# A change to a kernel

A Trainium2 kernel in raw Bass. Each change is traced through the code before it is run; then its result is given, and at the end why.

## The inputs

The reference program's inputs, by name, type and shape:

~~~text
x: float32 [128, 128, 256]
adj: int32 [128, 128, 128]
L0_gnn_weight: float32 [3, 256, 256]
L0_gnn_w_ih: float32 [768, 256]
L0_gnn_w_hh: float32 [768, 256]
L0_gnn_b_ih: float32 [768]
L0_gnn_b_hh: float32 [768]
L1_gnn_W: float32 [256, 256]
L1_gnn_a: float32 [1, 512]
~~~

## The kernel

This version passes the check below. Parts that the changes do not touch are left out, as marked.

~~~python
from contextlib import ExitStack
import concourse.bass as bass
from concourse import mybir
F32 = mybir.dt.float32
F32R = mybir.dt.float32r
F16 = mybir.dt.float16
I32 = mybir.dt.int32
ALU = mybir.AluOpType
ACT = mybir.ActivationFunctionType
AX_X = mybir.AxisListType.X
P = 128
D = 256
KC = D // P
GROUP = 4
T = GROUP * P
LAYERS = 3
GATES = 3 * KC
ALPHA = 0.2
EPS = 1e-5
MASKED = -1e30
HSCALE = 2048.0
STEPS = ("hn0", "r0", "in0", "z0", "hn1", "r1", "in1", "z1")
SIDE = {
    (0, 0): [("residual", 1, 0, -1), ("update", 1, 2, 1, -1)],
    (0, 1): [("first_transpose", 1, 0, 0)],
    (0, 2): [("neighbours", 1, 0, 0, 0)],
    (0, 3): [("residual", 1, 1, -1)],
    (0, 4): [("first_transpose", 1, 1, 0), ("update", 0, 0, 0, 0)],
    (0, 5): [("neighbours", 1, 0, 1, 0)],
    (0, 6): [("att_transpose", 0, 0, -1), ("stats_att", 1, -1)],
    (0, 7): [("att_transpose", 0, 1, -1)],
    (1, 0): [("update", 0, 0, 1, 0), ("apply_att", 1, -1)],
    (1, 1): [("transpose", 0, 1, 0, 0), ("project", 0, 0, -1)],
    (1, 2): [("split_state", 0, 1, 0, 0)],
    (1, 3): [("transpose", 0, 1, 1, 0), ("project", 0, 1, -1)],
    (1, 4): [("update", 1, 0, 0, 0), ("neighbours", 0, 1, 0, 0)],
    (1, 5): [("split_state", 0, 1, 1, 0), ("project", 0, 2, -1)],
    (1, 6): [("neighbours", 0, 1, 1, 0)],
    (1, 7): [("project", 0, 3, -1)],
    (2, 0): [("update", 1, 0, 1, 0), ("att_transpose", 1, 0, -1)],
    (2, 1): [("transpose", 1, 1, 0, 0), ("scores", 0, -1)],
    (2, 2): [("split_state", 1, 1, 0, 0)],
    (2, 3): [("att_transpose", 1, 1, -1), ("softmax", 0, -1)],
    (2, 4): [("update", 0, 1, 0, 0), ("split_state", 1, 1, 1, 0), ("neighbours", 1, 1, 0, 0)],
    (2, 5): [("transpose", 1, 1, 1, 0), ("project", 1, 0, -1)],
    (2, 6): [("probs_transpose", 0, -1)],
    (2, 7): [("neighbours", 1, 1, 1, 0)],
    (3, 0): [("update", 0, 1, 1, 0)],
    (3, 1): [("transpose", 0, 2, 0, 0), ("project", 1, 1, -1)],
    (3, 2): [("split_state", 0, 2, 0, 0)],
    (3, 3): [("transpose", 0, 2, 1, 0), ("project", 1, 2, -1)],
    (3, 4): [("update", 1, 1, 0, 0), ("neighbours", 0, 2, 0, 0)],
    (3, 5): [("split_state", 0, 2, 1, 0), ("project", 1, 3, -1)],
    (3, 6): [("neighbours", 0, 2, 1, 0)],
    (3, 7): [("attend", 0, 0, -1)],
    (4, 0): [("update", 1, 1, 1, 0), ("scores", 1, -1)],
    (4, 1): [("transpose", 1, 2, 0, 0), ("attend", 0, 1, -1)],
    (4, 2): [("split_state", 1, 2, 0, 0), ("softmax", 1, -1)],
    (4, 3): [("transpose", 1, 2, 1, 0), ("stats_gnn", 0, 1)],
    (4, 4): [("update", 0, 2, 0, 0), ("neighbours", 1, 2, 0, 0)],
    (4, 5): [("probs_transpose", 1, -1), ("split_state", 1, 2, 1, 0), ("apply_gnn", 0, 1)],
    (4, 6): [("neighbours", 1, 2, 1, 0), ("split_gnn", 0, 1)],
    (4, 7): [("attend", 1, 0, -1)],
    (5, 0): [("residual", 0, 0, 0), ("update", 0, 2, 1, 0)],
    (5, 1): [("first_transpose", 0, 0, 1), ("attend", 1, 1, -1)],
    (5, 2): [("neighbours", 0, 0, 0, 1), ("stats_gnn", 1, 1)],
    (5, 3): [("residual", 0, 1, 0)],
    (5, 4): [("first_transpose", 0, 1, 1), ("update", 1, 2, 0, 0)],
    (5, 5): [("neighbours", 0, 0, 1, 1), ("stats_att", 0, 0)],
    (5, 6): [("apply_gnn", 1, 1)],
    (5, 7): [("split_gnn", 1, 1), ("apply_att", 0, 0)],
}
SETUP_SIDE = {
    9: [("stats_gnn", 0)],
    17: [("stats_gnn", 1), ("apply_gnn", 0), ("split_gnn", 0)],
    21: [("first_transpose", 0, 0)],
    22: [("neighbours", 0, 0)],
    23: [("first_transpose", 0, 1)],
    24: [("neighbours", 0, 1)],
}
HEAD = [("apply_gnn", 1), ("split_gnn", 1)]
TAIL = [("residual", 1, 0), ("update", 1, 2, 1), ("residual", 1, 1), ("att_transpose", 0, 0), ("stats_att", 1),
        ("att_transpose", 0, 1), ("project", 0, 0), ("project", 0, 1), ("project", 0, 2), ("project", 0, 3),
        ("apply_att", 1), ("scores", 0), ("att_transpose", 1, 0), ("att_transpose", 1, 1), ("softmax", 0),
        ("project", 1, 0), ("project", 1, 1), ("project", 1, 2), ("project", 1, 3),
        ("probs_transpose", 0), ("scores", 1), ("softmax", 1), ("attend", 0, 0), ("attend", 0, 1), ("probs_transpose", 1),
        ("attend", 1, 0), ("attend", 1, 1)]
def per_group(p, a):
    return p * 2 + a + 1
def per_chunk(p, a, c):
    return p * 4 + 2 * a + c + 1
def per_graph(p, a, b):
    return p * 8 + 4 * a + b + 1
def per_gate(p, a, layer, c):
    return p * 12 + 4 * layer + 2 * a + c + 1
def per_later_layer(p, a, layer, c):
    return p * 8 + 4 * (layer - 1) + 2 * a + c + 1
def per_load(p):
    return p * 16 + 16
def wait_reached(engine, semaphore, count):
    if not (isinstance(count, int) and count < 1):
        engine.wait_ge(semaphore, count)
def graph_blocks(nc, x, adj, weight, w_ih, w_hh, b_ih, b_hh, att_w, att_a, out):
    graphs = x.shape[0]
    pairs = graphs // (2 * GROUP)
    assert x.shape[1:] == (P, D) and weight.shape[0] == LAYERS and graphs == pairs * 2 * GROUP
    ctx = ExitStack()
    with ctx:
        def sb(name, shape, dtype):
            return ctx.enter_context(nc.sbuf_tensor(name, shape, dtype))
        def sem(name):
            return ctx.enter_context(nc.semaphore(name))
        ident = sb("ident", [P, P], F32)
        wi_hi = sb("wi_hi", [P, LAYERS, KC, 3 * D], F32R)
        wi_lo = sb("wi_lo", [P, LAYERS, KC, 3 * D], F32R)
        wh_hi = sb("wh_hi", [P, KC, 3 * D], F32R)
        wh_lo = sb("wh_lo", [P, KC, 3 * D], F32R)
        wa_hi = sb("wa_hi", [P, KC, D + 2], F32R)
        wa_lo = sb("wa_lo", [P, KC, D + 2], F32R)
        bih = sb("bih", [P, GATES], F32)
        bhh = sb("bhh", [P, GATES], F32)
        b_rz = sb("b_rz", [P, 4], F32)
        b_hn = sb("b_hn", [P, KC], F32)
        consts = sb("consts", [P, 4, GROUP], F32)
        quarter, per_d, eps, minus_half = (consts[:, i, :] for i in range(4))
        def both(name, shape, dtype):
            return [sb(f"{name}{a}", shape, dtype) for a in range(2)]
# ... lines 128 to 138 left out
        def bank(name):
            return ctx.enter_context(nc.psum_tensor(name, [P, 512], F32))
        nb_bank, t_bank = bank("nb_bank"), bank("t_bank")
        KINDS = ("gnn", "att")
# ... lines 143 to 151 left out
        LN_STEPS = 10
        first_ht_hi_ready, nb_hi_ready = sem("first_ht_hi_ready"), sem("nb_hi_ready")
        first_ht_lo_ready, nb_lo_ready = sem("first_ht_lo_ready"), sem("nb_lo_ready")
        h_lo_ready, x1_ready = sem("h_lo_ready"), sem("x1_ready")
        nb_done, first_t_done = sem("nb_done"), sem("first_t_done")
# ... lines 157 to 159 left out
        def dram_group(view, index):
            return view[bass.ds(index, 1)].rearrange("n t b d -> (n t) b d")
        def exists(p):
            return not isinstance(p, int) or 0 <= p < pairs
        def load_gnn(sp, p, a):
            index = sp.snap(p * 2 + a)
            wait_reached(sp, relu_gnn_ready, per_group(p - 1, a))
            sp.dma_start(x_in[a][:], dram_group(x_v, index)).then_inc(x_in_loaded[a], 16)
            wait_reached(sp, adj_s_ready, per_group(p - 1, a))
            sp.dma_start(adj_in[a][:], dram_group(adj_v, index)).then_inc(adj_in_loaded[a], 16)
        def statistics(kind, source):
            for b in range(GROUP):
                last = nc.vector.bn_stats(stats[kind][:, b, :], source[:, b, :])
            last.then_inc(stats_ready[kind], 1)
        def stats_gnn(dve, p, a):
            dve.wait_ge(x_in_loaded[a], per_load(p))
            wait_reached(dve, ln_step["gnn"], (per_group(p, a) - 1) * LN_STEPS)
            statistics("gnn", x_in[a])
            dve.wait_ge(adj_in_loaded[a], per_load(p))
            wait_reached(dve, nb_done, per_gate(p - 1, a, 2, 1))
            nc.vector.tensor_scalar(adj_s[a][:], adj_in[a][:], 0.0, 1.0 / HSCALE, ALU.not_equal,
                                    ALU.mult).then_inc(adj_s_ready, 1)
        def split_gnn(dve, p, a):
            dve.wait_ge(first_h_hi_ready, per_group(p, a))
            for c in range(KC):
                last = nc.vector.scalar_tensor_tensor(h_lo[a][:, c], relu_gnn[:, :, c * P:(c + 1) * P], HSCALE,
                                                      h_hi[a][:, c], ALU.mult, ALU.subtract)
            last.then_inc(first_h_lo_ready, 1)
        def norm(kind, source, target, ready):
            rstd, shift = ln[kind][7], ln[kind][9]
            for b in range(GROUP):
                last = nc.scalar.activation(target[:, b, :], source[:, b, :], ACT.Relu,
                                            bias=shift[:, b:b + 1], scale=rstd[:, b:b + 1])
            last.then_inc(ready, 1)
        def apply_gnn(act, p, a):
            wait_reached(act, first_t_done, per_chunk(p, a, 0) - 1)
            wait_reached(act, first_h_lo_ready, per_group(p, a) - 1)
            act.wait_ge(ln_step["gnn"], per_group(p, a) * LN_STEPS)
            norm("gnn", x_in[a], relu_gnn, relu_gnn_ready)
            wait_reached(act, nb_done, per_gate(p - 1, a, 2, 1))
            act.wait_ge(relu_gnn_ready, per_group(p, a))
            for c in range(KC):
                last = nc.scalar.activation(h_hi[a][:, c], relu_gnn[:, :, c * P:(c + 1) * P], ACT.Copy,
                                            scale=HSCALE)
            last.then_inc(first_h_hi_ready, 1)
        def norm_factors(pool, kind, p, a, last_read):
            base = (per_group(p, a) - 1) * LN_STEPS
            st = stats[kind]
            total, gap, m2, gap2, gap2_4, m2_d, var, rstd, scaled, shift, var_eps = ln[kind]
            step = ln_step[kind]
            pool.wait_ge(stats_ready[kind], per_group(p, a))
            wait_reached(pool, last_read, per_group(p, a) - 1)
            nc.gpsimd.tensor_tensor(total, st[:, :, 1], st[:, :, 4], ALU.add).then_inc(step, 1)
            nc.gpsimd.tensor_tensor(gap, st[:, :, 1], st[:, :, 4], ALU.subtract).then_inc(step, 1)
            nc.gpsimd.tensor_tensor(m2, st[:, :, 2], st[:, :, 5], ALU.add).then_inc(step, 1)
            pool.wait_ge(step, base + 2)
            nc.gpsimd.tensor_tensor(scaled, total, minus_half, ALU.mult)
            nc.gpsimd.tensor_tensor(gap2, gap, gap, ALU.mult).then_inc(step, 1)
            pool.wait_ge(step, base + 3)
            nc.gpsimd.tensor_tensor(m2_d, m2, per_d, ALU.mult).then_inc(step, 1)
            pool.wait_ge(step, base + 4)
            nc.gpsimd.tensor_tensor(gap2_4, gap2, quarter, ALU.mult).then_inc(step, 1)
            pool.wait_ge(step, base + 6)
            nc.gpsimd.tensor_tensor(var, gap2_4, m2_d, ALU.add).then_inc(step, 1)
            pool.wait_ge(step, base + 7)
            nc.gpsimd.tensor_tensor(var_eps, var, eps, ALU.add).then_inc(step, 1)
            pool.wait_ge(step, base + 8)
            nc.gpsimd.tensor_tensor(rstd, var_eps, minus_half, ALU.pow).then_inc(step, 1)
            pool.wait_ge(step, base + 9)
            nc.gpsimd.tensor_tensor(shift, scaled, rstd, ALU.mult).then_inc(step, 1)
        def products(bank_ap, terms, start=True, stop=True):
            todo = [m for w_hi, w_lo, d_hi, d_lo in terms for m in ((w_hi, d_hi), (w_hi, d_lo), (w_lo, d_hi))]
            for i, (w, d) in enumerate(todo):
                last = nc.tensor.matmul(bank_ap, w, d, start=start and i == 0,
                                        stop=stop and i == len(todo) - 1)
            return last
        def group_transposes(source, blocks):
            for b in range(GROUP):
                last = nc.tensor.transpose(t_bank[:, b * P:(b + 1) * P], blocks(source, b), ident[:])
            return last
        def first_transpose_pe(pe, p, a, c):
            pe.wait_ge(relu_gnn_ready, per_group(p, a))
            wait_reached(pe, first_ht_lo_ready, per_chunk(p, a, c) - 1)
            wait_reached(pe, x1_ready, per_chunk(p - 1, a, c))
            group_transposes(relu_gnn, lambda s, b: s[:, b, c * P:(c + 1) * P]).then_inc(first_t_done, 1)
        def neighbours_pe(pe, p, a, layer, c):
            n = per_gate(p, a, layer, c)
            if layer == 0:
                pe.wait_ge(first_h_lo_ready, per_group(p, a))
                pe.wait_ge(adj_s_ready, per_group(p, a))
            else:
                pe.wait_ge(h_lo_ready, per_later_layer(p, a, layer, c))
            wait_reached(pe, nb_lo_ready, n - 1)
# ... lines 253 to 258 left out
        def first_transpose_act(act, p, a, c):
            act.wait_ge(first_t_done, per_chunk(p, a, c))
            nc.scalar.activation(ht[a][:, c, :], t_bank[:], ACT.Copy)
            nc.scalar.activation(ht_hi[0][a][:, c, :], t_bank[:], ACT.Copy).then_inc(first_ht_hi_ready, 1)
        def neighbours_act(act, p, a, layer, c):
            act.wait_ge(nb_done, per_gate(p, a, layer, c))
            nc.scalar.activation(nb_hi[a][:, c, :], nb_bank[:], ACT.Copy).then_inc(nb_hi_ready, 1)
        def low_part(lo, whole, hi, ready):
            nc.vector.tensor_tensor(lo, whole, hi.bitcast(F32), ALU.subtract).then_inc(ready, 1)
        def first_transpose_dve(dve, p, a, c):
            dve.wait_ge(first_ht_hi_ready, per_chunk(p, a, c))
            low_part(ht_lo[0][a][:, c, :], t_bank[:], ht_hi[0][a][:, c, :], first_ht_lo_ready)
        def neighbours_dve(dve, p, a, layer, c):
            dve.wait_ge(nb_hi_ready, per_gate(p, a, layer, c))
            low_part(nb_lo[a][:, c, :], nb_bank[:], nb_hi[a][:, c, :], nb_lo_ready)
        with ExitStack() as setup:
            def tmp(name, shape, dtype=F32):
                return setup.enter_context(nc.sbuf_tensor(name, shape, dtype))
# ... lines 277 to 285 left out
            banks = [setup.enter_context(nc.psum_tensor(f"setup_bank{i}", [P, 512], F32)) for i in range(4)]
            LOADS = ("ih", "w", "hh", "att", "col", "bih", "bhh")
            loaded = {what: setup.enter_context(nc.semaphore(f"{what}_loaded")) for what in LOADS}
            ident_ready = setup.enter_context(nc.semaphore("ident_ready"))
            bank_full = setup.enter_context(nc.semaphore("bank_full"))
            hi_ready = setup.enter_context(nc.semaphore("hi_ready"))
            bank_read = setup.enter_context(nc.semaphore("bank_read"))
            bias_step = setup.enter_context(nc.semaphore("bias_step"))
            COLS = (slice(0, 2 * D), slice(2 * D, 3 * D))
            HALF = (slice(0, 3 * P), slice(3 * P, 6 * P))
# ... lines 296 to 303 left out
            def setup_order(fill, side):
                for n, (what, where, which) in enumerate(fills):
                    fill(n, what, where, which)
                    for stage, *group in SETUP_SIDE.get(n, ()):
                        if stage in side:
                            side[stage](0, *group)
            def split_target(what, where, which):
                if what == "ih":
                    return ih_hi[:, where, HALF[which]], ih_lo[:, where, HALF[which]], 1.0
                if what == "w":
                    layer, e = where
                    return w_hi[:, layer, e, :], w_lo[:, layer, e, :], 1.0
                if what == "hh":
                    return wh_hi[:, where, COLS[which]], wh_lo[:, where, COLS[which]], (0.5 if which else 1.0)
                if what == "att":
                    return wa_hi[:, where, :], wa_lo[:, where, :], 1.0
                layer, k = where
                return wi_hi[:, layer, k, COLS[which]], wi_lo[:, layer, k, COLS[which]], 1.0
            with nc.Block() as block:
                @block.sync
                def _(sp):
                    sp.dma_start(raw_ih[:], w_ih.rearrange("(c p) e -> p c e", p=P)).then_inc(loaded["ih"], 16)
                    sp.dma_start(raw_w[:], weight.rearrange("l (c p) e -> p l c e", p=P)).then_inc(loaded["w"], 16)
                    load_gnn(sp, 0, 0)
                    sp.dma_start(raw_hh[:], w_hh.rearrange("(c p) e -> p c e", p=P)).then_inc(loaded["hh"], 16)
                    load_gnn(sp, 0, 1)
                    sp.dma_start(raw_att[:], att_w.rearrange("(c p) f -> p c f", p=P)).then_inc(loaded["att"], 16)
                    with nc.allow_non_contiguous_dma(reason="small vectors, once"):
                        sp.dma_start(att_col[:], att_a.rearrange("o (w k p) -> p (o w) k", w=2, p=P)).then_inc(loaded["col"], 16)
                        sp.dma_start(bih[:], b_ih.rearrange("(c p) -> p c", p=P)).then_inc(loaded["bih"], 16)
                        sp.dma_start(bhh[:], b_hh.rearrange("(c p) -> p c", p=P)).then_inc(loaded["bhh"], 16)
                @block.gpsimd
                def _(pool):
                    nc.gpsimd.memset(ident[:], 0.0).then_inc(ident_ready, 1)
                    nc.gpsimd.memset(quarter, 0.25)
                    nc.gpsimd.memset(per_d, 1.0 / D)
                    nc.gpsimd.memset(eps, EPS)
                    nc.gpsimd.memset(minus_half, -0.5).then_inc(ident_ready, 1)
                    pool.wait_ge(ident_ready, 2)
                    nc.gpsimd.affine_select(out=ident[:], in_=ident[:], compare_op=ALU.not_equal, fill=1.0, base=0,
                                            pattern=[[-1, P]], channel_multiplier=1).then_inc(ident_ready, 1)
                    setup_order(lambda *fill: None, {
                        "stats_gnn": lambda p, a: norm_factors(pool, "gnn", p, a, relu_gnn_ready)})
                @block.tensor
                def _(pe):
                    def fill(n, what, where, which):
                        bank = banks[n % 4]
                        if what != "wi":
# ... lines 352 to 354 left out
                        if what == "ih":
                            for j in range(3):
                                last = nc.tensor.transpose(bank[:, j * P:(j + 1) * P],
                                                           raw_ih[:, 3 * which + j, where * P:(where + 1) * P], ident[:])
                        elif what == "w":
                            layer, e = where
# ... lines 361 to 363 left out
                        elif what == "hh":
                            for j in range(4 if which == 0 else 2):
                                last = nc.tensor.transpose(bank[:, j * P:(j + 1) * P],
                                                           raw_hh[:, 4 * which + j, where * P:(where + 1) * P], ident[:])
                        elif what == "att":
                            for j in range(KC):
# ... lines 370 to 372 left out
                            for j in range(KC):
                                last = nc.tensor.matmul(bank[:, D:D + 2], raw_att[:, j, where * P:(where + 1) * P],
                                                        att_col[:, :, j], start=(j == 0), stop=(j == KC - 1))
                        else:
                            layer, k = where
                            cols = COLS[which]
                            pe.wait_ge(bank_read, transposed)
                            last = products(bank[:, 0:cols.stop - cols.start],
# ... lines 381 to 383 left out
                    pe.wait_ge(ident_ready, 3)
                    setup_order(fill, {"first_transpose": lambda *which: first_transpose_pe(pe, *which),
                                       "neighbours": lambda p, a, c: neighbours_pe(pe, p, a, 0, c)})
                @block.scalar
                def _(act):
                    def fill(n, *which):
                        hi, _, scale = split_target(*which)
                        act.wait_ge(bank_full, n + 1)
                        nc.scalar.activation(hi, banks[n % 4][:, 0:hi.shape[-1]], ACT.Copy,
                                             scale=scale).then_inc(hi_ready, 1)
                    setup_order(fill, {"apply_gnn": lambda p, a: apply_gnn(act, p, a),
                                       "first_transpose": lambda *which: first_transpose_act(act, *which),
                                       "neighbours": lambda p, a, c: neighbours_act(act, p, a, 0, c)})
                @block.vector
                def _(dve):
                    def fill(n, *which):
                        hi, lo, scale = split_target(*which)
                        dve.wait_ge(hi_ready, n + 1)
                        nc.vector.scalar_tensor_tensor(lo, banks[n % 4][:, 0:lo.shape[-1]], scale, hi.bitcast(F32),
                                                       ALU.mult, ALU.subtract).then_inc(bank_read, 1)
                    setup_order(fill, {"stats_gnn": lambda p, a: stats_gnn(dve, p, a),
                                       "split_gnn": lambda p, a: split_gnn(dve, p, a),
                                       "first_transpose": lambda *which: first_transpose_dve(dve, *which),
                                       "neighbours": lambda p, a, c: neighbours_dve(dve, p, a, 0, c)})
                    for what in ("bih", "bhh"):
# ... lines 409 to 430 left out
        pt_hi = sb("pt_hi", [P, GROUP, P], F32R)
        pt_lo = sb("pt_lo", [P, GROUP, P], F32R)
        row_max = sb("row_max", [P, GROUP], F32)
        minus_max = sb("minus_max", [P, GROUP], F32)
        row_sum = sb("row_sum", [P, GROUP], F32)
        row_inv = sb("row_inv", [P, GROUP], F32)
        hn_bank, r_bank, in_bank, z_bank = bank("hn_bank"), bank("r_bank"), bank("in_bank"), bank("z_bank")
        w_bank, s_bank = bank("w_bank"), bank("s_bank")
        def project_bank(p, b):
            return (w_bank, hn_bank, r_bank, in_bank)[b] if isinstance(p, int) and p == pairs - 1 else w_bank
        def attend_bank(p, half):
            return (z_bank, nb_bank)[half] if isinstance(p, int) and p == pairs - 1 else w_bank
        x_res_loaded = [sem(f"x_res_loaded{a}") for a in range(2)]
        adj_att_loaded = [sem(f"adj_att_loaded{a}") for a in range(2)]
        out_stored = [sem(f"out_stored{a}") for a in range(2)]
        hn_done, r_done, in_done, z_done = sem("hn_done"), sem("r_done"), sem("in_done"), sem("z_done")
        t_done, res_t_done, att_t_done = sem("t_done"), sem("res_t_done"), sem("att_t_done")
        wh_done, s2_done, probs_t_done, attend_done = (sem("wh_done"), sem("s2_done"), sem("probs_t_done"),
                                                       sem("attend_done"))
        hn_ready, tanh_r_ready, n_ready, tanh_z_ready = (sem("hn_ready"), sem("tanh_r_ready"), sem("n_ready"),
                                                         sem("tanh_z_ready"))
        ht_hi_ready = sem("ht_hi_ready")
        h_hi_ready = sem("h_hi_ready")
        relu_att_ready = sem("relu_att_ready")
        ut_hi_ready, wh_hi_ready, prob_ready, pt_hi_ready = (sem("ut_hi_ready"), sem("wh_hi_ready"),
                                                             sem("prob_ready"), sem("pt_hi_ready"))
        rn_ready, n_pre_ready, diff_ready, zdiff_ready, h_ready = (sem("rn_ready"), sem("n_pre_ready"),
                                                                   sem("diff_ready"), sem("zdiff_ready"),
                                                                   sem("h_ready"))
        ht_lo_ready = sem("ht_lo_ready")
        ut_lo_ready, wh_lo_ready, pt_lo_ready = sem("ut_lo_ready"), sem("wh_lo_ready"), sem("pt_lo_ready")
        mask_ready, sum_ready, leaky_ready, masked_ready, max_ready, minus_max_ready = (
            sem("mask_ready"), sem("sum_ready"), sem("leaky_ready"), sem("masked_ready"), sem("max_ready"),
            sem("minus_max_ready"))
        inv_ready, row_scale_ready, out_ready = sem("inv_ready"), sem("row_scale_ready"), sem("out_ready")
        def slots(p, gate, side):
            for slot in range(2 * LAYERS):
                for step in range(len(STEPS)):
                    gate(p, slot % 2, slot // 2, STEPS[step][:-1], step // 4)
                    for stage, *which, offset in SIDE.get((slot, step), ()):
                        if stage in side and exists(p + offset):
                            side[stage](p + offset, *which)
        def all_pairs(engine, gate, side):
            for stage, *which in HEAD:
                if stage in side:
                    side[stage](0, *which)
            slots(0, gate, side)
            with engine.Fori(1, pairs - 1) as p:
                slots(p, gate, side)
            slots(pairs - 1, gate, side)
            for stage, *which in TAIL:
                if stage in side:
                    side[stage](pairs - 1, *which)
        with nc.Block() as block:
            @block.sync
            def _(sp):
                def store(p, a):
                    index = sp.snap(p * 2 + a)
                    sp.wait_ge(out_ready, per_chunk(p, a, 1))
                    sp.dma_start(dram_group(out_v, index), x_res[a][:]).then_inc(out_stored[a], 16)
                def load_att(p, a):
                    index = sp.snap(p * 2 + a)
                    wait_reached(sp, out_stored[a], per_load(p - 1))
                    sp.dma_start(x_res[a][:], dram_group(x_v, index)).then_inc(x_res_loaded[a], 16)
                    wait_reached(sp, mask_ready, per_group(p - 1, a))
                    sp.dma_start(adj_att[a][:], dram_group(adj_v, index)).then_inc(adj_att_loaded[a], 16)
                def pair(p):
                    for a in range(2):
                        if exists(p + 1):
                            load_gnn(sp, p + 1, a)
                    for a in range(2):
                        if exists(p - 1):
                            store(p - 1, a)
                        load_att(p, a)
                pair(0)
                with sp.Fori(1, pairs - 1) as p:
                    pair(p)
                pair(pairs - 1)
                for a in range(2):
# ... lines 510 to 513 left out
            def _(pe):
                def gate(p, a, layer, name, c):
                    n = per_gate(p, a, layer, c)
                    row = {"hn": 4, "r": 0, "in": 4, "z": 2}[name] + c
                    cols = slice(row * P, (row + 1) * P)
                    from_h = [(wh_hi[:, k, cols], wh_lo[:, k, cols], ht_hi[layer % 2][a][:, k, :],
                               ht_lo[layer % 2][a][:, k, :]) for k in range(KC)]
                    from_nb = [(wi_hi[:, layer, k, cols], wi_lo[:, layer, k, cols], nb_hi[a][:, k, :],
                                nb_lo[a][:, k, :]) for k in range(KC)]
                    if name == "hn":
                        if c == 0 and layer == 0:
                            pe.wait_ge(first_ht_lo_ready, per_chunk(p, a, 1))
                        elif c == 0:
                            pe.wait_ge(ht_lo_ready, per_later_layer(p, a, layer, 1))
                        wait_reached(pe, hn_ready, n - 1)
                        products(hn_bank[:], from_h).then_inc(hn_done, 1)
                    elif name == "r":
                        wait_reached(pe, tanh_r_ready, n - 1)
                        products(r_bank[:], from_h, stop=False)
                        if c == 0:
                            pe.wait_ge(nb_lo_ready, per_gate(p, a, layer, 1))
                        products(r_bank[:], from_nb, start=False).then_inc(r_done, 1)
                    elif name == "in":
                        wait_reached(pe, n_pre_ready, n - 1)
                        products(in_bank[:], from_nb).then_inc(in_done, 1)
                    else:
                        wait_reached(pe, tanh_z_ready, n - 1)
                        products(z_bank[:], from_h + from_nb).then_inc(z_done, 1)
                def columns_of(source, b):
                    return source[:, b * P:(b + 1) * P]
                def transpose(p, a, layer, c):
                    pe.wait_ge(h_ready, per_gate(p, a, layer - 1, c))
                    wait_reached(pe, h_lo_ready, per_later_layer(p, a, layer, c) - 1)
                    if layer == 1 and a == 0 and c == 0:
                        pe.wait_ge(first_ht_lo_ready, per_chunk(p, 1, 1))
                    if layer == 1 and (a, c) != (0, 1):
                        before = {(0, 0): (0, 1), (1, 0): (1, 0), (1, 1): (1, 1)}[a, c]
                        wait_reached(pe, ut_lo_ready, per_chunk(p - 1, *before))
                    group_transposes(ht[a][:, c, :], columns_of).then_inc(t_done, 1)
                def residual(p, a, c):
                    pe.wait_ge(h_ready, per_gate(p, a, LAYERS - 1, c))
                    wait_reached(pe, x1_ready, per_chunk(p, a, c) - 1)
                    if a == 0 and c == 0:
                        pe.wait_ge(h_lo_ready, per_later_layer(p, 1, 2, 1))
                    if exists(p + 1) and (a, c) != (0, 0):
                        before = (0, 0) if a == 0 else ((0, 1) if c == 0 else (1, 0))
                        pe.wait_ge(first_ht_lo_ready, per_chunk(p + 1, *before))
                    group_transposes(ht[a][:, c, :], columns_of).then_inc(res_t_done, 1)
                def att_transpose(p, a, c):
                    pe.wait_ge(relu_att_ready, per_group(p, a))
                    wait_reached(pe, ut_lo_ready, per_chunk(p, a, c) - 1)
                    if a == 0 and c == 0:
                        pe.wait_ge(x1_ready, per_chunk(p, 1, 1))
                        if exists(p + 1):
                            pe.wait_ge(first_ht_lo_ready, per_chunk(p + 1, 1, 1))
                    if a == 1 and exists(p + 1):
                        before = (0, 1) if c == 0 else (1, 0)
                        pe.wait_ge(h_lo_ready, per_later_layer(p + 1, before[0], 1, before[1]))
                    group_transposes(relu_att, lambda s, b: s[:, b, c * P:(c + 1) * P]).then_inc(att_t_done, 1)
                def project(p, a, b):
                    n = per_graph(p, a, b)
                    pe.wait_ge(ut_lo_ready, per_chunk(p, a, 1))
                    last_pair = project_bank(p, 1) is not w_bank
                    wait_reached(pe, wh_lo_ready, n - 4 if last_pair else n - 1)
                    if a == 0 and b == 0:
                        wait_reached(pe, out_ready, per_chunk(p - 1, 1, 1))
                    if last_pair and a == 0 and b == 0:
                        pe.wait_ge(hn_ready, per_gate(p, 1, LAYERS - 1, 1))
                        pe.wait_ge(tanh_r_ready, per_gate(p, 1, LAYERS - 1, 1))
                        pe.wait_ge(n_pre_ready, per_gate(p, 1, LAYERS - 1, 1))
                    nodes = slice(b * P, (b + 1) * P)
                    products(project_bank(p, b)[:, 0:D + 2],
                             [(ut_hi[:, k, nodes], ut_lo[:, k, nodes], wa_hi[:, k, :], wa_lo[:, k, :])
                              for k in range(KC)]).then_inc(wh_done, 1)
                def scores(p, a):
                    pe.wait_ge(wh_lo_ready, per_graph(p, a, GROUP - 1))
                    wait_reached(pe, pt_lo_ready, per_group(p, a) - 1)
                    for b in range(GROUP):
                        last = nc.tensor.transpose(s_bank[:, b * P:(b + 1) * P],
                                                   s12[a][:, b, 1:2].broadcast_to([P, P]), ident[:])
                    last.then_inc(s2_done, 1)
                def probs_transpose(p, a):
                    pe.wait_ge(prob_ready, per_group(p, a))
                    for b in range(GROUP):
                        last = nc.tensor.transpose(s_bank[:, b * P:(b + 1) * P], prob[:, b, :], ident[:])
                    last.then_inc(probs_t_done, 1)
                def attend(p, a, half):
                    n = per_chunk(p, a, half)
                    pe.wait_ge(pt_lo_ready, per_group(p, a))
                    pe.wait_ge(wh_lo_ready, per_graph(p, a, GROUP - 1))
                    last_pair = attend_bank(p, half) is not w_bank
                    if last_pair and a == 0:
                        pe.wait_ge(tanh_z_ready, per_gate(p, 1, LAYERS - 1, 1))
                        pe.wait_ge(nb_lo_ready, per_gate(p, 1, LAYERS - 1, 1))
                    else:
                        wait_reached(pe, out_ready, n - 2 if last_pair else n - 1)
                    if a == 0 and half == 0:
                        pe.wait_ge(wh_lo_ready, per_graph(p, 1, GROUP - 1))
                    for i in range(2):
                        b = 2 * half + i
                        last = products(attend_bank(p, half)[:, i * D:(i + 1) * D],
                                        [(pt_hi[:, b, :], pt_lo[:, b, :], wh_out_hi[a][:, b, :], wh_out_lo[a][:, b, :])])
                    last.then_inc(attend_done, 1)
                all_pairs(pe, gate, {
                    "first_transpose": lambda *which: first_transpose_pe(pe, *which), "transpose": transpose, "residual": residual,
                    "att_transpose": att_transpose, "neighbours": lambda *which: neighbours_pe(pe, *which),
                    "project": project, "scores": scores, "probs_transpose": probs_transpose, "attend": attend})
            @block.scalar
            def _(act):
                def gate(p, a, layer, name, c):
                    n = per_gate(p, a, layer, c)
                    if name == "hn":
                        act.wait_ge(hn_done, n)
                        wait_reached(act, rn_ready, n - 2)
                        nc.scalar.activation(hn_b[c][:], hn_bank[:], ACT.Identity,
                                             bias=b_hn[:, c:c + 1]).then_inc(hn_ready, 1)
                    elif name == "r":
                        act.wait_ge(r_done, n)
                        wait_reached(act, rn_ready, n - 2)
                        nc.scalar.activation(tanh_r[c][:], r_bank[:], ACT.Tanh, bias=b_rz[:, c:c + 1],
                                             scale=0.5).then_inc(tanh_r_ready, 1)
                    elif name == "z":
                        act.wait_ge(n_pre_ready, n)
                        wait_reached(act, h_ready, n - 2)
                        nc.scalar.activation(n_out[c][:], n_pre[c][:], ACT.Tanh,
                                             bias=bih[:, 4 + c:5 + c]).then_inc(n_ready, 1)
                        act.wait_ge(z_done, n)
                        wait_reached(act, zdiff_ready, n - 2)
                        nc.scalar.activation(tanh_z[c][:], z_bank[:], ACT.Tanh, bias=b_rz[:, 2 + c:3 + c],
                                             scale=0.5).then_inc(tanh_z_ready, 1)
                def split_state(p, a, layer, c):
                    act.wait_ge(h_ready, per_gate(p, a, layer - 1, c))
                    nc.scalar.activation(ht_hi[layer % 2][a][:, c, :], ht[a][:, c, :],
                                         ACT.Copy).then_inc(ht_hi_ready, 1)
                def apply_att(p, a):
                    wait_reached(act, att_t_done, per_chunk(p, a, 0) - 1)
                    act.wait_ge(ln_step["att"], per_group(p, a) * LN_STEPS)
                    norm("att", x_res[a], relu_att, relu_att_ready)
                def transpose(p, a, layer, c):
                    act.wait_ge(t_done, per_later_layer(p, a, layer, c))
                    nc.scalar.activation(h_hi[a][:, c].rearrange("p b t -> p (b t)"), t_bank[:], ACT.Copy,
                                         scale=HSCALE).then_inc(h_hi_ready, 1)
                def att_transpose(p, a, c):
                    act.wait_ge(att_t_done, per_chunk(p, a, c))
                    wait_reached(act, wh_done, per_graph(p, a, 0) - 1)
                    nc.scalar.activation(ut_hi[:, c, :], t_bank[:], ACT.Copy).then_inc(ut_hi_ready, 1)
                def project(p, a, b):
                    act.wait_ge(wh_done, per_graph(p, a, b))
                    nc.scalar.activation(wh_out_hi[a][:, b, :], project_bank(p, b)[:, 0:D], ACT.Copy).then_inc(wh_hi_ready, 1)
                def softmax(p, a):
                    act.wait_ge(minus_max_ready, per_group(p, a))
                    wait_reached(act, probs_t_done, per_group(p, a) - 1)
                    for b in range(GROUP):
                        last = nc.scalar.activation(prob[:, b, :], score[:, b, :], ACT.Exp,
                                                    bias=minus_max[:, b:b + 1], accum_out=row_sum[:, b:b + 1])
                    last.then_inc(prob_ready, 1)
                def probs_transpose(p, a):
                    act.wait_ge(probs_t_done, per_group(p, a))
                    nc.scalar.activation(pt_hi[:].rearrange("p b t -> p (b t)"), s_bank[:],
                                         ACT.Copy).then_inc(pt_hi_ready, 1)
                all_pairs(act, gate, {
                    "apply_gnn": lambda p, a: apply_gnn(act, p, a), "apply_att": apply_att, "split_state": split_state,
                    "first_transpose": lambda *which: first_transpose_act(act, *which), "transpose": transpose,
                    "att_transpose": att_transpose, "neighbours": lambda *which: neighbours_act(act, *which),
                    "project": project, "softmax": softmax,
                    "probs_transpose": probs_transpose})
            @block.vector
            def _(dve):
                def gate(p, a, layer, name, c):
                    n = per_gate(p, a, layer, c)
                    if name == "r":
                        dve.wait_ge(hn_ready, n)
                        dve.wait_ge(tanh_r_ready, n)
                        wait_reached(dve, n_ready, n - 2)
                        nc.vector.scalar_tensor_tensor(n_pre[c][:], tanh_r[c][:], 1.0, hn_b[c][:], ALU.add,
                                                       ALU.mult).then_inc(rn_ready, 1)
                    elif name == "in":
                        dve.wait_ge(rn_ready, n)
                        dve.wait_ge(in_done, n)
                        nc.vector.tensor_tensor(n_pre[c][:], n_pre[c][:], in_bank[:], ALU.add).then_inc(n_pre_ready, 1)
                def update(p, a, layer, c):
                    n = per_gate(p, a, layer, c)
                    dve.wait_ge(n_ready, n)
                    wait_reached(dve, h_ready, n - 2)
                    nc.vector.tensor_tensor(diff[c][:], ht[a][:, c, :], n_out[c][:], ALU.subtract).then_inc(diff_ready, 1)
                    dve.wait_ge(diff_ready, n)
                    dve.wait_ge(tanh_z_ready, n)
                    nc.vector.scalar_tensor_tensor(diff[c][:], tanh_z[c][:], 1.0, diff[c][:], ALU.add,
                                                   ALU.mult).then_inc(zdiff_ready, 1)
                    dve.wait_ge(zdiff_ready, n)
                    nc.vector.scalar_tensor_tensor(ht[a][:, c, :], diff[c][:], 0.5, n_out[c][:], ALU.mult,
                                                   ALU.add).then_inc(h_ready, 1)
                def split_state(p, a, layer, c):
                    q = layer % 2
                    dve.wait_ge(ht_hi_ready, per_later_layer(p, a, layer, c))
                    low_part(ht_lo[q][a][:, c, :], ht[a][:, c, :], ht_hi[q][a][:, c, :], ht_lo_ready)
                def stats_att(p, a):
                    dve.wait_ge(x1_ready, per_chunk(p, a, 1))
                    wait_reached(dve, ln_step["att"], (per_group(p, a) - 1) * LN_STEPS)
                    statistics("att", x_res[a])
                def transpose(p, a, layer, c):
                    dve.wait_ge(h_hi_ready, per_later_layer(p, a, layer, c))
                    nc.vector.scalar_tensor_tensor(h_lo[a][:, c].rearrange("p b t -> p (b t)"), t_bank[:], HSCALE,
                                                   h_hi[a][:, c].rearrange("p b t -> p (b t)"), ALU.mult,
                                                   ALU.subtract).then_inc(h_lo_ready, 1)
                def residual(p, a, c):
                    dve.wait_ge(x_res_loaded[a], per_load(p))
                    dve.wait_ge(res_t_done, per_chunk(p, a, c))
                    part = x_res[a][:, :, c * P:(c + 1) * P]
                    nc.vector.tensor_tensor(part, part, t_bank[:].rearrange("p (b t) -> p b t", b=GROUP),
                                            ALU.add).then_inc(x1_ready, 1)
                def att_transpose(p, a, c):
                    dve.wait_ge(ut_hi_ready, per_chunk(p, a, c))
                    low_part(ut_lo[:, c, :], t_bank[:], ut_hi[:, c, :], ut_lo_ready)
                def project(p, a, b):
                    dve.wait_ge(wh_hi_ready, per_graph(p, a, b))
                    nc.vector.tensor_copy(s12[a][:, b, :], project_bank(p, b)[:, D:D + 2])
                    low_part(wh_out_lo[a][:, b, :], project_bank(p, b)[:, 0:D], wh_out_hi[a][:, b, :], wh_lo_ready)
                def scores(p, a):
                    n = per_group(p, a)
                    dve.wait_ge(adj_att_loaded[a], per_load(p))
# ... lines 735 to 751 left out
                    nc.vector.tensor_scalar(minus_max[:], row_max[:], -1.0, None, ALU.mult).then_inc(minus_max_ready, 1)
                def probs_transpose(p, a):
                    n = per_group(p, a)
                    dve.wait_ge(prob_ready, n)
                    nc.vector.reciprocal(row_inv[:], row_sum[:]).then_inc(inv_ready, 1)
                    dve.wait_ge(inv_ready, n)
                    nc.vector.scalar_tensor_tensor(row_scale[a][:], row_max[:], 0.5 * MASKED, row_inv[:], ALU.is_gt,
                                                   ALU.mult).then_inc(row_scale_ready, 1)
                    dve.wait_ge(pt_hi_ready, n)
                    low_part(pt_lo[:].rearrange("p b t -> p (b t)"), s_bank[:],
                             pt_hi[:].rearrange("p b t -> p (b t)"), pt_lo_ready)
                def attend(p, a, half):
                    dve.wait_ge(attend_done, per_chunk(p, a, half))
                    dve.wait_ge(row_scale_ready, per_group(p, a))
                    for i in range(2):
                        b = 2 * half + i
                        last = nc.vector.scalar_tensor_tensor(x_res[a][:, b, :], attend_bank(p, half)[:, i * D:(i + 1) * D],
                                                              row_scale[a][:, b:b + 1], x_res[a][:, b, :], ALU.mult,
                                                              ALU.add)
                    last.then_inc(out_ready, 1)
                all_pairs(dve, gate, {
                    "stats_gnn": lambda p, a: stats_gnn(dve, p, a), "split_gnn": lambda p, a: split_gnn(dve, p, a),
                    "stats_att": stats_att,
                    "update": update, "split_state": split_state,
                    "first_transpose": lambda *which: first_transpose_dve(dve, *which),
                    "transpose": transpose, "residual": residual, "att_transpose": att_transpose,
                    "neighbours": lambda *which: neighbours_dve(dve, *which), "project": project, "scores": scores,
                    "probs_transpose": probs_transpose, "attend": attend})
            @block.gpsimd
            def _(pool):
                all_pairs(pool, lambda *step: None, {
                    "stats_gnn": lambda p, a: norm_factors(pool, "gnn", p, a, relu_gnn_ready),
                    "stats_att": lambda p, a: norm_factors(pool, "att", p, a, relu_att_ready)})
_INS = ["x", "adj", "L0_gnn_weight", "L0_gnn_w_ih", "L0_gnn_w_hh", "L0_gnn_b_ih", "L0_gnn_b_hh", "L1_gnn_W",
        "L1_gnn_a"]
def kernel(**inputs):
# ... lines 788 to 793 left out
    for name in _INS:
        a = _np.ascontiguousarray(inputs[name])
        arrays[f"in_{name}_dram"] = a
        args.append(nc.dram_tensor(f"in_{name}_dram", a.shape, _mybir.dt.from_np(a.dtype), kind="ExternalInput").ap())
    out = nc.dram_tensor("out_dram", inputs["x"].shape, _mybir.dt.float32, kind="ExternalOutput").ap()
# ... lines 799 to 802 left out
~~~

## The check

Each version is built for the chip and then run in the instruction-level simulator with its race detector on. The run must end, and the outputs must be finite and agree with the reference within bounds. A version can fail by a data race, a semaphore race, a deadlock, NaN or inf, wrong values, a read of memory that it has not written, or a refusal by the build. The simulator fills memory that was never written with NaN and refuses most reads of bytes that still belong to an earlier tile.

## Change 1, to the kernel above

~~~diff
--- before.py
+++ after.py
@@ -79,12 +79,19 @@
     24: [("neighbours", 0, 1)],
 }
 HEAD = [("apply_gnn", 1), ("split_gnn", 1)]
-TAIL = [("residual", 1, 0), ("update", 1, 2, 1), ("residual", 1, 1), ("att_transpose", 0, 0), ("stats_att", 1),
-        ("att_transpose", 0, 1), ("project", 0, 0), ("project", 0, 1), ("project", 0, 2), ("project", 0, 3),
-        ("apply_att", 1), ("scores", 0), ("att_transpose", 1, 0), ("att_transpose", 1, 1), ("softmax", 0),
-        ("project", 1, 0), ("project", 1, 1), ("project", 1, 2), ("project", 1, 3),
-        ("probs_transpose", 0), ("scores", 1), ("softmax", 1), ("attend", 0, 0), ("attend", 0, 1), ("probs_transpose", 1),
-        ("attend", 1, 0), ("attend", 1, 1)]
+LAST_SLOT_SIDE = {
+    (5, 0): [("residual", 0, 0, 0), ("update", 0, 2, 1, 0)],
+    (5, 1): [("attend", 1, 1, -1)],
+    (5, 2): [("residual", 0, 1, 0), ("stats_att", 0, 0)],
+    (5, 4): [("update", 1, 2, 0, 0), ("apply_att", 0, 0)],
+    (5, 6): [("att_transpose", 0, 0, 0)],
+    (5, 7): [("att_transpose", 0, 1, 0)],
+}
+TAIL = [("update", 1, 2, 1), ("residual", 1, 0), ("project", 0, 0), ("project", 0, 1), ("project", 0, 2),
+        ("residual", 1, 1), ("stats_att", 1), ("project", 0, 3), ("scores", 0), ("apply_att", 1), ("softmax", 0),
+        ("att_transpose", 1, 0), ("probs_transpose", 0), ("att_transpose", 1, 1), ("attend", 0, 0),
+        ("attend", 0, 1), ("project", 1, 0), ("project", 1, 1), ("project", 1, 2), ("project", 1, 3),
+        ("scores", 1), ("softmax", 1), ("probs_transpose", 1), ("attend", 1, 0), ("attend", 1, 1)]
 def per_group(p, a):
     return p * 2 + a + 1
 def per_chunk(p, a, c):
@@ -467,7 +474,8 @@
             for slot in range(2 * LAYERS):
                 for step in range(len(STEPS)):
                     gate(p, slot % 2, slot // 2, STEPS[step][:-1], step // 4)
-                    for stage, *which, offset in SIDE.get((slot, step), ()):
+                    last_slot = slot == 2 * LAYERS - 1 and not exists(p + 1)
+                    for stage, *which, offset in (LAST_SLOT_SIDE if last_slot else SIDE).get((slot, step), ()):
                         if stage in side and exists(p + offset):
                             side[stage](p + offset, *which)
         def all_pairs(engine, gate, side):
@@ -555,6 +563,8 @@
                     wait_reached(pe, x1_ready, per_chunk(p, a, c) - 1)
                     if a == 0 and c == 0:
                         pe.wait_ge(h_lo_ready, per_later_layer(p, 1, 2, 1))
+                    if a == 1 and c == 0 and not exists(p + 1):
+                        pe.wait_ge(ut_lo_ready, per_chunk(p, 0, 1))
                     if exists(p + 1) and (a, c) != (0, 0):
                         before = (0, 0) if a == 0 else ((0, 1) if c == 0 else (1, 0))
                         pe.wait_ge(first_ht_lo_ready, per_chunk(p + 1, *before))
@@ -562,10 +572,9 @@
                 def att_transpose(p, a, c):
                     pe.wait_ge(relu_att_ready, per_group(p, a))
                     wait_reached(pe, ut_lo_ready, per_chunk(p, a, c) - 1)
-                    if a == 0 and c == 0:
+                    if a == 0 and c == 0 and exists(p + 1):
                         pe.wait_ge(x1_ready, per_chunk(p, 1, 1))
-                        if exists(p + 1):
-                            pe.wait_ge(first_ht_lo_ready, per_chunk(p + 1, 1, 1))
+                        pe.wait_ge(first_ht_lo_ready, per_chunk(p + 1, 1, 1))
                     if a == 1 and exists(p + 1):
                         before = (0, 1) if c == 0 else (1, 0)
                         pe.wait_ge(h_lo_ready, per_later_layer(p + 1, before[0], 1, before[1]))
~~~

### Trace

1. The diff, in order.
   - `LAST_SLOT_SIDE` is new. It gives the side stages of slot 5 in the last pair. `residual(0,1)` and `stats_att(0)` move to (5,2), `apply_att(0)` to (5,4), and `att_transpose(0,0)` and `(0,1)` enter at (5,6) and (5,7). It touches `t_bank`, `x_res[0]`, `relu_att`, `ut_hi`, `ut_lo`.
   - `TAIL` is reordered. `attend` for group 0 now precedes `project(1,0)` to `project(1,3)`, and the residuals interleave with group 0's projects.
   - `slots` selects the new table when `slot == 5 and not exists(p + 1)`.
   - `residual` on PE gains a wait on `ut_lo_ready` for `(1,0)` in the last pair.
   - `att_transpose` on PE loses its `x1_ready` wait of `per_chunk(p,1,1)` for `(0,0)` in the last pair.

2. Table selection. `exists` returns True when `p` is not an int, so the `Fori` body keeps `SIDE`. `slots(0, ...)` has `exists(1)` True with more than one pair. Only `slots(pairs - 1, ...)` meets the new table. The offset +1 entries dropped from it (`first_transpose`, `neighbours`, `stats_gnn` and so on) would have been skipped there anyway. `attend(1,1,-1)` stays at (5,1). Nothing is lost or doubled: the old last slot's stages are all present, and both `att_transpose(0,c)` stages have left `TAIL`.

3. `t_bank` in the last pair, with p the last index. PE uses it in this order: `residual(0,0)`, `residual(0,1)`, `att_transpose(0,0)`, `att_transpose(0,1)`, `residual(1,0)`, `residual(1,1)`, `att_transpose(1,0)`, `att_transpose(1,1)`.
   - `residual(0,0)` waits `h_lo_ready` for `(1,2,1)`, the last transpose's DVE reader.
   - `residual(0,1)` waits `x1_ready` of 4p+1, the reader of `(0,0)`.
   - Can `att_transpose(0,0)` overwrite the bank while `residual(0,1)` is still being read, now that its `x1_ready` wait is gone? It waits `relu_att_ready` of 2p+1. That is incremented by `apply_att(0)`, which waits `ln_step["att"]`; the pool chain behind it waits `stats_ready`, and `stats_att(0)` does `dve.wait_ge(x1_ready, per_chunk(p, a, 1))`, 4p+2. The reader has therefore finished.
   - `att_transpose(0,1)` waits `ut_lo_ready` of 4p+1.
   - `residual(1,0)` waits `x1_ready` of 4p+2 and, by the new line, `ut_lo_ready` of 4p+2, the last reader of `att_transpose(0,1)`.
   - `residual(1,1)` waits 4p+3 of `x1_ready`. `att_transpose(1,0)` is covered through `relu_att_ready` of 2p+2, by the same chain from `x1_ready` 4p+4.
   The removed wait is replaced in every place.

4. Does the early `att_transpose(0,0)` overwrite `ut_hi` while older projects read it? The scalar side waits `wait_reached(act, wh_done, per_graph(p, a, 0) - 1)`, 8p, meaning all eight projects of pair p-1; these are issued by (3,5). For group 1 the value is 8p+4, all of group 0's projects, which remain before it in `TAIL`. `ut_lo` is written after `ut_hi_ready`, so the same wait covers it.

5. Does any engine stall inside the last slot? DVE does `residual(0,1)` and `stats_att(0)` at (5,2), after `update(0,2,1)` at (5,0), so `h_ready` reaches what PE's `residual(0,1)` waits for. Pool then computes ten steps, and ACT's `apply_att(0)` at (5,4) follows its own `hn1` gate, which needs only PE's `hn1`. PE reaches `att_transpose(0,0)` after `in1`; DVE's `in1` gate precedes its share of that stage. `z1` on PE follows, and ACT's `z1` at step 7 follows ACT's `att_transpose(0,0)`. All of these producers sit earlier in their streams.

6. `TAIL` on PE, start. `update(1,2,1)` belongs to DVE only. After `residual(1,0)`, `project(0,0)` waits `hn_ready`, `tanh_r_ready` and `n_pre_ready` for gate `(1,2,1)`, all made in slot 5, and `out_ready` of 4p for the `attend` of pair p-1. Its `wh_lo_ready` wait is 8p-3, already met. `project(0,1)` to `project(0,3)` use `hn_bank`, `r_bank`, `in_bank`. DVE's share brings `wh_lo_ready` to 8p+1, 8p+2, 8p+3 and, after `project(0,3)`, 8p+4. `scores(0)` waits `per_graph(p,0,3)` = 8p+4, which is reached. The DVE `scores` body is partly left out; its place in the order is unchanged relative to `softmax`.

7. `TAIL` on PE, middle. `att_transpose(1,0)` waits `relu_att_ready` of 2p+2 from `apply_att(1)`, which precedes `softmax(0)` on ACT. `probs_transpose(0)` waits `prob_ready` of 2p+1. `att_transpose(1,1)` waits `ut_lo_ready` of 4p+3. DVE reaches both in the same order, so this stretch moves on.

8. Then PE meets `attend(0,0)`. Its waits are `pt_lo_ready` 2p+1, `wh_lo_ready` 8p+4, then for the last pair `tanh_z_ready` and `nb_lo_ready`, all met. One more follows: `if a == 0 and half == 0: pe.wait_ge(wh_lo_ready, per_graph(p, 1, GROUP - 1))`. The value is 8p+4+3+1 = 8p+8.

9. Who raises `wh_lo_ready` from 8p+4 to 8p+8? The printed increments come from `low_part(..., wh_lo_ready)` in DVE's `project`, one per project. The four missing ones belong to `project(1,0)` to `project(1,3)`. DVE waits `wh_hi_ready` for each; ACT increments that only after `wh_done`; and `wh_done` comes from PE's `products(project_bank(p, b)...)`. In the new `TAIL` these PE projects stand after `attend(0,0)` and `attend(0,1)`. In the old `TAIL` they stood before.

10. Is the wait guarded against the last pair? The condition names only `a` and `half`. It sits outside the `last_pair` branch, and the diff does not touch `attend`. The PE stream therefore blocks on a wait whose increments depend on its own later instructions. DVE meanwhile sits in `attend(0,0)` on `attend_done` of 4p+1, ACT in `project(1,0)` on `wh_done`, and SP on `out_ready` for the final stores. The Trainium skill names unsatisfiable semaphore waits as a usual cause of kernel-level hangs.

11. Weighing. The `t_bank`, `ut` and `relu_att` orders hold by the waits quoted, so no earlier race shows. The wait of 8p+8 ahead of the only projects that can meet it is certain on every schedule and is reached in the last pair's tail. The forecast is a deadlock on PE at `attend(0,0)`.

Verdict before the run: it deadlocks (chance of passing: 2 in 100).

### Result

The version deadlocked.

~~~text
DeadlockException: Deadlock detected!
simulate(): machine quiescent with 21 timeline(s) still parked — deadlock:
  core 0 I-3262: parked on SemWait { wait: SyncWait { sync_type: semaphore, id: 167, ant_name: Some("wh_lo_ready"), wait_mode: sem_ge_imm, wait_value: Some(128), wait_reg: None }, receive_overhead_ns: 29 }
  core 0 I-4292: parked on SemWait { wait: SyncWait { sync_type: semaphore, id: 145, ant_name: Some("wh_done"), wait_mode: sem_ge_imm, wait_value: Some(125), wait_reg: None }, receive_overhead_ns: 8 }
[cut]
~~~

## Trying a fix

Steps 8 to 10 found it: `wh_lo_ready` 128 is 8p+8 with p = 15, and `wh_done` 125 is `project(1,0)`. The wait guards `w_bank`; the last pair's `attend` writes `z_bank` and `nb_bank`, so limiting it to earlier pairs keeps the new order. The message is cut.

~~~diff
--- before.py
+++ after.py
@@ -617,5 +617,5 @@
                     else:
                         wait_reached(pe, out_ready, n - 2 if last_pair else n - 1)
-                    if a == 0 and half == 0:
+                    if not last_pair and a == 0 and half == 0:
                         pe.wait_ge(wh_lo_ready, per_graph(p, 1, GROUP - 1))
                     for i in range(2):
~~~

In the last pair `attend(0,0)` still waits for group 0's `wh_lo_ready` and for the readers of `z_bank` and `nb_bank`, so PE goes on to `project(1,0)`, which uses other banks. Earlier pairs keep the wait. `probs_transpose(1)` still follows group 0's attends on PE, guarding `pt_hi`. The risk is a fault hidden until now, such as shared storage or a wait in the left-out lines; the printed orders hold, so a pass is likely. Chance of passing: 88 in 100.

The patched version passed the check.

The pass confirms that PE no longer needs group 1's projects before `attend(0,0)` and that the reordered last pair clears the check; the patched version was not run on a chip. The patch cures the fault. It adds no wait, keeps the whole reorder, and leaves the wait in place where `attend` and `project` share `w_bank`.

## Why change 1 failed

The deciding rule comes from the code: an engine runs its instructions in order, so PE can never pass a wait whose increments depend on matmuls that stand later in its own stream. Before the change, `TAIL` placed all eight projects ahead of `attend(0,0)`, which met the wait in the last pair too.

A chip would hang too (not run): the Trainium skill's page on debugging hangs lists unsatisfiable semaphore waits as a cause.

The trace in hindsight. Steps 8 to 10 decided it: the wait of 8p + 8, its four missing increments and the absence of a last-pair guard.

One detail is false. Step 5 says ACT's `hn1` gate "needs only PE's `hn1`"; it also waits `rn_ready` at n - 2, 190 in the last slot, met by slot 4's DVE gate, so nothing stalls there.

Step 10's word that SP waits on `out_ready` for the final stores rests on left-out lines, and the part of the message that is printed does not show it. The patched version's pass supports the `t_bank` ordering of step 3 in the simulator; it settles nothing about the chip.

To carry over. When stages are reordered in a shared list that drives every engine, check each moved stage's waits against the producers now behind it, including waits in unchanged code that exist to protect a bank the special case no longer shares.
